# A change to a kernel

A Trainium2 kernel in Tile. Each change is traced through the code before it is run; then its result is given, and at the end why.

## The inputs

From the reference program:

~~~python
kernel_name = 'mk_adj_resnorm_d2_adj_256_572df4'
def setup_inputs(seed: int = 0):
    np.random.seed(seed)
    _w = jnp.asarray
    def _rec_inputs():
        import jax
        import jax.numpy as jnp
        _gk = jax.random.key(seed)
        x = -0.0002928 + 1 * jax.random.normal(jax.random.fold_in(_gk, 1), (16, 1024, 256), jnp.float32)
        _a = jax.random.bernoulli(jax.random.fold_in(_gk, 2), 0.015625, (1024, 1024))
        _a = jnp.logical_or(_a, jnp.swapaxes(_a, -1, -2))
        _a = jnp.logical_or(_a, jnp.eye(1024, dtype=bool))
        _af = _a.astype(jnp.float32)
        _af = _af * jax.random.uniform(jax.random.fold_in(_gk, 3), (1024, 1024), jnp.float32, 0.05, 5.06092)
        adj = _af
        return x, adj
    x, adj = _rec_inputs()
    def _L0_gnn_setup():
        import jax, jax.numpy as jnp
        import numpy as np
        HEADS = 4
        key = jax.random.key(seed)
        k1, k2, k3 = jax.random.split(key, 3)
        B, N, C = (16, 1024, 256)
        x = jax.random.normal(k1, (B, N, C), dtype=jnp.float32)
        para = jnp.ones((1, C, 32, 32), dtype=jnp.float32)
        adj = jax.random.normal(k2, (N, N), dtype=jnp.float32)
        kv_w = jax.random.normal(k3, (C, 2 * C), dtype=jnp.float32) * 0.02
        return {'x': x, 'para': para, 'adj': adj, 'kv_w': kv_w}
    _L0_gnn_all = _L0_gnn_setup()
    _L0_gnn_in = {k: v for k, v in _L0_gnn_all.items() if k in ('para', 'kv_w', )}
    del _L0_gnn_all
    def _L1_gnn_setup():
        import jax, jax.numpy as jnp
        import numpy as np
        N = 6890
        B = 32
        IN_DIM = 256
        HID_DIM = 128
        def _make_adj(key):
            a = jax.random.uniform(key, (N, N), dtype=jnp.float32)
            a = (a < 0.001).astype(jnp.float32)
            a = jnp.maximum(a, a.T)
            deg = jnp.sum(a, axis=1, keepdims=True)
            return a / jnp.maximum(deg, 1.0)
        def _graph_conv(x, adj, w_loop, w_neigh, b):
            loop = jnp.einsum('bnd,dh->bnh', x, w_loop)
            neigh = jnp.einsum('nm,bmh->bnh', adj, jnp.einsum('bnd,dh->bnh', x, w_neigh))
            return loop + neigh + b
        key = jax.random.key(seed)
        k = jax.random.split(key, 8)
        s1 = 1.0 / np.sqrt(IN_DIM)
        s2 = 1.0 / np.sqrt(HID_DIM)
        return {'x': jax.random.normal(k[0], (B, N, IN_DIM), dtype=jnp.float32), 'adj': _make_adj(k[1]), 'w1_loop': jax.random.normal(k[2], (IN_DIM, HID_DIM), dtype=jnp.float32) * s1, 'w1_neigh': jax.random.normal(k[3], (IN_DIM, HID_DIM), dtype=jnp.float32) * s1, 'b1': jnp.zeros((HID_DIM,), dtype=jnp.float32), 'w2_loop': jax.random.normal(k[4], (HID_DIM, IN_DIM), dtype=jnp.float32) * s2, 'w2_neigh': jax.random.normal(k[5], (HID_DIM, IN_DIM), dtype=jnp.float32) * s2, 'b2': jnp.zeros((IN_DIM,), dtype=jnp.float32)}
    _L1_gnn_all = _L1_gnn_setup()
    _L1_gnn_in = {k: v for k, v in _L1_gnn_all.items() if k in ('w1_loop', 'w1_neigh', 'b1', 'w2_loop', 'w2_neigh', 'b2', )}
    del _L1_gnn_all
    return {
        "x": x,
        "adj": adj,
        "L0_gnn_para": _L0_gnn_in["para"],
        "L0_gnn_kv_w": _L0_gnn_in["kv_w"],
        "L1_gnn_w1_loop": _L1_gnn_in["w1_loop"],
        "L1_gnn_w1_neigh": _L1_gnn_in["w1_neigh"],
        "L1_gnn_b1": _L1_gnn_in["b1"],
        "L1_gnn_w2_loop": _L1_gnn_in["w2_loop"],
        "L1_gnn_w2_neigh": _L1_gnn_in["w2_neigh"],
        "L1_gnn_b2": _L1_gnn_in["b2"],
    }
~~~

## The kernel

This version passes the check below. Parts that the changes do not touch are left out, as marked.

~~~python
import math
from contextlib import ExitStack
import concourse.bass as bass
import concourse.tile as tile
from concourse import mybir
from concourse.bass import ts
from concourse.masks import make_identity
from concourse._compat import with_exitstack
F32 = mybir.dt.float32
I32 = mybir.dt.int32
AF = mybir.ActivationFunctionType
ALU = mybir.AluOpType
# ... lines 13 to 28 left out
):
    nc = tc.nc
    B, N, C = x.shape
    P = 128
    NT = N // P
    NC = C // P
    HEADS = 4
    HD = C // HEADS
    HID = w1_loop.shape[1]
    FB = 512
    NJ = N // FB
    TJ = FB // P
    EPS = 1e-5
    EPS2 = EPS / 2.25
# ... lines 43 to 46 left out
    S = 32
    NB = N // S
    LIFT = 32.0
    UNITS = [(pair, j) for pair in range(NC) for j in range(NJ)]
    Q = P // S
    const = ctx.enter_context(tc.tile_pool(name="const", bufs=1))
    xpool = ctx.enter_context(tc.tile_pool(name="xpool", bufs=3))
    work = ctx.enter_context(tc.tile_pool(name="work", bufs=1))
    small = ctx.enter_context(tc.tile_pool(name="small", bufs=4))
    psum = ctx.enter_context(tc.tile_pool(name="psum", bufs=2, space=bass.MemoryType.PSUM))
    dram = ctx.enter_context(tc.tile_pool(name="dram", bufs=2, space=bass.MemoryType.DRAM))
    def big_psum(name):
        return psum.tile([P, N], F32, tag="big", name=name, bufs=3)
    def half_psum(name):
        return big_psum(name)[:, 0:FB]
    def bank_psum(name):
        return psum.tile([P, FB], F32, tag="bank", name=name, bufs=2)
    def load_x(b, name):
        xb = xpool.tile([P, NT, C], F32, tag="x", name=f"x_{name}")
        nc.sync.dma_start(out=xb, in_=x[b].rearrange("(t p) c -> p t c", p=P))
        return xb
    def row_tile(name):
        return work.tile([P, N], F32, tag="row", name=name, bufs=ROWS)
    def load_blocked(b, name):
        tiles = []
        for cc in range(NC):
            t = row_tile(f"xB_{name}_{cc}")
# ... lines 74 to 80 left out
    x_first = xpool.tile([P, NT, C], F32, tag="x", name="x_0")
    kvw_sb = const.tile([P, NC, 2 * C], F32, name="kvw_sb")
    for t0 in range(0, NT, 2):
        nc.sync.dma_start(out=x_first[:, t0:t0 + 2, :],
                          in_=x[0, t0 * P:(t0 + 2) * P, :].rearrange("(t p) c -> p t c", p=P))
    for eng, cols in (nc.scalar, slice(0, C)), (nc.sync, slice(C, 2 * C)):
        eng.dma_start(out=kvw_sb[:, :, cols], in_=kv_w[:, cols].rearrange("(cc p) f -> p cc f", p=P))
    w1l_sb = const.tile([P, NC, HID], F32, name="w1l_sb")
    w1n_sb = const.tile([P, NC, HID], F32, name="w1n_sb")
    w2l_sb = const.tile([HID, C], F32, name="w2l_sb")
    w2n_sb = const.tile([HID, C], F32, name="w2n_sb")
# ... lines 92 to 97 stand in the diff
            a11, a21, a12, a22 = (kvw_sb[:, cc, ts(2 * k + kb, P)] for cc in range(NC) for kb in range(NC))
            s1, s2, s3, s4 = (t[:, ts(4 * k + n, P)] for n in range(4))
            nc.gpsimd.tensor_add(s1, a21, a22)
            nc.gpsimd.tensor_sub(s2, s1, a11)
            nc.gpsimd.tensor_sub(s3, a11, a21)
            nc.gpsimd.tensor_sub(s4, a12, s2)
        nc.sync.dma_start(out=kv_sums, in_=t)
        return t
    def load_weights():
        nc.sync.dma_start(out=w1l_sb, in_=w1_loop.rearrange("(cc p) f -> p cc f", p=P))
        nc.sync.dma_start(out=w1n_sb, in_=w1_neigh.rearrange("(cc p) f -> p cc f", p=P))
        nc.sync.dma_start(out=w2l_sb, in_=w2_loop)
        nc.sync.dma_start(out=w2n_sb, in_=w2_neigh)
        nc.sync.dma_start(out=b1_sb, in_=b1.rearrange("(p o) -> p o", o=1))
        nc.sync.dma_start(out=b2_sb, in_=b2.rearrange("(o f) -> o f", o=1).to_broadcast([P, C]))
        for w in (w2l_sb, w2n_sb, b2_sb):
# ... lines 114 to 119 stand in the diff
    nc.gpsimd.memset(neg_half, -0.5)
    ones_sb = const.tile([P, 1], F32, name="ones_sb")
    nc.gpsimd.memset(ones_sb, 1.0)
    fold = const.tile([P, Q, S], F32, name="fold")
    nc.vector.tensor_reduce(fold[:, 0, :], ident.rearrange("p (i k) -> p k i", k=S), AX.X, ALU.add)
    for a in range(1, Q):
        nc.vector.tensor_copy(fold[:, a, :], fold[:, 0, :])
    c_sums = const.tile([P, S + NT], F32, name="c_sums")
# ... lines 128 to 133 left out
    far_adj = {n: dram.tile([2, P, N], F32, tag=f"adj_{n}", name=f"adjT_{n}", bufs=1)
               for n in (*QUARTERS.values(), 1, 2, 3, 4)}
    def fetch(n, name):
        rows = []
        for h in range(2):
            rows.append(row_tile(f"adj_{n}_{name}_{h}"))
            nc.sync.dma_start(out=rows[h], in_=far_adj[n][h])
        return rows
    def store(n, rows):
        for h in range(2):
            nc.sync.dma_start(out=far_adj[n][h], in_=rows[h])
    def of_rows(rows, k):
        return rows[k // 2][:, ts(k % 2, FB)]
# ... lines 147 to 150 left out
    def adj_sums(quarters, k):
        w11, w12, w21, w22 = (of_rows(quarters[ij], k) for ij in QUARTERS)
        t13, t24 = (row_tile(f"adjT_{n}_{k}") for n in (13, 24))
        t = {1: t13[:, 0:FB], 3: t13[:, FB:N], 2: t24[:, 0:FB], 4: t24[:, FB:N]}
# ... lines 155 to 160 left out
    def adj_blocked(mt):
        t = row_tile(f"adjB_{mt}")
# ... lines 163 to 167 left out
    def channel_major(blocked, name):
        dst = work.tile([P, NC, N], F32, tag="xT", name=name, bufs=2)
        for cc in range(NC):
            nc.vector.transpose(dst[:, cc, :], blocked[cc])
        return dst
    def prepare_first(xb):
        xT = work.tile([P, NC, N], F32, tag="xT", name="xT_0", bufs=2)
        pts = [[half_psum(f"xT_ps_0_{cc}") for cc in range(NC)], [bank_psum(f"xT_ps_1_{cc}") for cc in range(NC)]]
        for j in range(NJ):
# ... lines 177 to 179 left out
            for cc in range(NC):
                (nc.vector.tensor_copy if cc else nc.scalar.copy)(xT[:, cc, ts(j, FB)], pts[j][cc])
        return xT
    def first_sums(xb):
        c_col = small.tile([P, NT], F32, tag="c_col", name="c_col_0", bufs=1)
        for j in range(NJ):
            rows = slice(j * TJ, (j + 1) * TJ)
# ... lines 187 to 195 left out
    def fold_sums(part, name, psum_tile=bank_psum):
        pm = psum_tile(f"{name}_ps")
        nc.tensor.matmul(pm[:, 0:NB], fold.rearrange("p a k -> p (a k)"), part[:, 0, :], start=True, stop=True)
        return pm[:, 0:NB]
    def join(part):
        nc.vector.tensor_add(part[:, 0, :], part[:, 0, :], part[:, 1, :])
    class NodeSums:
# ... lines 203 to 209 left out
        def turn(self):
            self.turned = small.tile([P, S], F32, tag="mean", name=f"c_turned_{self.name}", bufs=2)
            nc.vector.transpose(self.turned, self.square)
        def line(self):
            self.nodes = dram.tile([1, N], F32, tag="line", name=f"line_{self.name}")
            dst = self.nodes.rearrange("o (t a r) -> a (o t) r", a=Q, r=S)
            for a in range(Q):
                nc.sync.dma_start(out=dst[a], in_=self.turned[a * S:a * S + NT, :])
        def row(self):
            self.q.c_row = work.tile([P, N], F32, tag="c_row", name=f"c_row_{self.name}")
            nc.sync.dma_start(out=self.q.c_row, in_=self.nodes.to_broadcast([P, N]))
        def all(self):
            self.turn()
            self.line()
            self.row()
    def statistics(mv, xb, ts_, name):
        for t in ts_:
            st = small.tile([P, nc.vector.BN_STATS_DIM], F32, tag="st", name=f"st_{name}_{t}")
            nc.vector.bn_stats(st, xb[:, t, :])
            nc.vector.bn_aggr(mv[:, t, :], st)
    def reciprocal_deviation(mv, name, eps, count=NT):
        rstd = small.tile([P, NT], F32, tag="rstd", name=f"rstd_{name}", bufs=2)[:, 0:count]
        nc.vector.tensor_scalar_add(rstd, mv[:, :, 1], eps)
        nc.gpsimd.tensor_tensor(rstd, rstd, neg_half[:, 0:count], ALU.pow)
        return rstd
    def normalize(mv, rstd, xb, count=NT):
        for t in range(count):
            nc.vector.tensor_scalar(xb[:, t, :], xb[:, t, :], mv[:, t, 0:1], rstd[:, t:t + 1],
                                    op0=ALU.subtract, op1=ALU.mult)
    def layernorm(xb, name):
        mv = small.tile([P, NT, 2], F32, tag="mv", name=f"mv_{name}", bufs=2)
        statistics(mv, xb, range(NT), name)
        normalize(mv, reciprocal_deviation(mv, name, EPS), xb)
    def by_node(t):
        return t.rearrange("p (bn r) -> p bn r", r=S)
    class BlockedNorm:
        def __init__(self, xB, sums, name):
            self.xB, self.sums, self.name = xB, sums, name
        def mean(self):
            mean = small.tile([P, NB], F32, tag="mean", name=f"mean1_{self.name}", bufs=2)
            nc.vector.tensor_scalar_mul(mean, fold_sums(self.sums, f"sum1_{self.name}"), 1.0 / C)
            for cc in range(NC):
                x_cc = by_node(self.xB[cc])
                nc.vector.tensor_sub(x_cc, x_cc, mean.unsqueeze(2).to_broadcast([P, NB, S]))
        def squares(self):
            self.sq = [row_tile(f"sq_{self.name}_{cc}") for cc in range(NC)]
            for cc in range(NC):
                nc.scalar.activation(self.sq[cc], self.xB[cc], AF.Square)
        def sum_squares(self):
            self.part = small.tile([P, NC, NB], F32, tag="part", name=f"sq_part_{self.name}", bufs=2)
# ... lines 260 to 268 stand in the diff
            for cc in range(NC):
                x_cc = by_node(self.xB[cc])
                nc.vector.tensor_mul(x_cc, x_cc, self.rstd.unsqueeze(2).to_broadcast([P, NB, S]))
        def spread(self):
            self.x1T = channel_major(self.xB, f"x1T_{self.name}")
            self.nodes = nodes = dram.tile([N, C], F32, tag="x1d", name=f"x1d_{self.name}", bufs=3)
            for cc in range(NC):
                for a in range(Q):
                    c0 = cc * P + a * S
                    nc.sync.dma_start(out=nodes[:, c0:c0 + S].rearrange("(bn k) r -> k bn r", k=S),
                                      in_=by_node(self.xB[cc][a * S:(a + 1) * S, :]))
    def keys(b, xT, between=lambda: None):
        kT = work.tile([P, NC, N], F32, tag="kT", name=f"kT_{b}")
        for kb in range(NC):
            pk = big_psum(f"k_ps_{b}_{kb}")
            for j in range(NJ):
                if kb == 1 and j == 1:
                    between()
# ... lines 287 to 289 left out
            nc.scalar.copy(kT[:, kb, :], pk)
        return kT
    def value_group(b, v, xT, g, copy):
        per = FB // C
        pv = bank_psum(f"v_ps_{b}_{g}")
        for i in range(per):
            for cc in range(NC):
                nc.tensor.matmul(pv[:, ts(i, C)], xT[:, cc, ts(g * per + i, P)], kvw_sb[:, cc, C:2 * C],
                                 start=(cc == 0), stop=(cc == NC - 1))
        copy(v[:, g * per:(g + 1) * per, :], pv.rearrange("p (i c) -> p i c", c=C))
    def values(b, xT, copy=nc.scalar.copy, groups=NT * C // FB):
        v = work.tile([P, NT, C], F32, tag="v", name=f"v_{b}")
        for g in range(groups):
            value_group(b, v, xT, g, copy)
        return v
    class KeysValues:
# ... lines 306 to 310 left out
        def first_sums(self):
            w11, w12, w21, w22 = (self.xT[:, cc, ts(j, FB)] for cc in range(NC) for j in range(NJ))
            t13, t24 = (row_tile(f"K_{self.b}_{k}") for k in range(2))
            t1, t3, t2, t4 = t13[:, 0:FB], t13[:, FB:N], t24[:, 0:FB], t24[:, FB:N]
            nc.vector.tensor_sub(t1, w12, w11)
            nc.vector.tensor_sub(t2, w22, t1)
            self.w = {1: w11, 2: w21, 3: w22, 4: t4, 5: t1, 6: t2, 7: t3}
# ... lines 318 to 322 left out
        def load(self, t=None):
            if t is None:
                t = row_tile(f"kv_sums_{self.b}")
                nc.sync.dma_start(out=t, in_=kv_sums)
            self.a = []
            for k in range(2):
                a11, a21, a12, a22 = (kvw_sb[:, cc, ts(2 * k + kb, P)] for cc in range(NC) for kb in range(NC))
                s1, s2, s3, s4 = (t[:, ts(4 * k + n, P)] for n in range(4))
                self.a.append({1: a11, 2: a12, 3: s4, 4: a22, 5: s1, 6: s2, 7: s3})
        def key(self, n, dst, again=False):
            nc.tensor.matmul(dst, self.a[0][n], self.w[n], start=not again, stop=True, skip_group_check=again)
        def value(self, n, dst, again=False):
# ... lines 335 to 337 left out
        def run(self, between=lambda: None, later=lambda: None):
            self.start()
            self.middle(between, later)
            return self.end()
        def start(self):
# ... lines 343 to 345 left out
            def copies(name):
                s12, s34 = (row_tile(f"{name}snap_{b}_{k}") for k in range(2))
                return s12[:, 0:FB], s12[:, FB:N], s34[:, 0:FB], s34[:, FB:N]
            self.ksnap, self.vsnap = copies("k"), copies("v")
            p1, y1 = self.ksnap[0], self.vsnap[0]
# ... lines 351 to 364 left out
        def middle(self, between, later, sixth=lambda: None, seventh=lambda: None, third=None,
                   copies=(nc.scalar.copy,) * 3):
            b, kT, block, tiles = self.b, self.kT, self.block, self.tiles
            add = nc.vector.tensor_add
            (_, u1, u3, p7), (_, z1, z3, y7) = self.ksnap, self.vsnap
            k_first, v_first = self.k_first, self.v_first
            copy = copies[0]
# ... lines 372 to 376 left out
            copy = copies[1]
# ... lines 378 to 388 left out
            copy = copies[2]
            later()
            def lower():
                add(kT[:, 1, FB:N], u3, p7)
                add(block(1, 1), tiles(z3), tiles(y7))
# ... lines 394 to 403 left out
        def end(self):
            add = nc.vector.tensor_add
# ... lines 406 to 410 left out
    class Queries:
# ... lines 412 to 427 left out
        def likeness(self, t):
            wg = row_tile(f"wg_{self.b}_{t}")
            nc.scalar.activation(wg, self.c_row, AF.Abs, bias=self.c_col[:, t:t + 1], scale=-1.0)
            nc.scalar.activation(wg, wg, AF.Tanh, scale=-0.5 / C)
            self.wg[t] = wg
# ... lines 433 to 449 left out
    class FastQueries(Queries):
# ... lines 451 to 455 left out
        def left(self, eng):
            s12, s34 = (row_tile(f"S_{self.b}_{k}").rearrange("p (s t c) -> p s t c", s=2, c=P) for k in range(2))
            eng.tensor_add(s12[:, 0], self.block(1, 0), self.block(1, 1))
            eng.tensor_sub(s12[:, 1], s12[:, 0], self.block(0, 0))
            eng.tensor_sub(s34[:, 0], self.block(0, 0), self.block(1, 0))
            eng.tensor_sub(s34[:, 1], self.block(0, 1), s12[:, 1])
            self.S = [s12[:, 0], s12[:, 1], s34[:, 0], s34[:, 1]]
        def right(self, k):
# ... lines 464 to 468 left out
            t4 = self.t4[:, ts(k % 2, FB)]
# ... lines 470 to 478 left out
        def step(self, k, halfway=None, at=7):
# ... lines 480 to 485 left out
            t12, t4 = self.T.pop(k)
# ... lines 487 to 495 left out
        def end(self, between, aside):
# ... lines 497 to 500 left out
            add = nc.vector.tensor_add
            p1 = row_tile(f"P1_{self.b}")[:, h0]
# ... lines 503 to 514 left out
        def scale(self):
# ... lines 516 to 518 left out
    class Attention:
# ... lines 520 to 524 left out
        def scores(self, u, first=None, summed=True):
            b, (pair, j) = self.b, UNITS[u]
            self.pr[u] = prs = []
            for mt in range(NT):
# ... lines 529 to 535 left out
                for s in range(2):
                    rows = slice(s * HD, (s + 1) * HD)
# ... lines 538 to 558 left out
        def partial(self, u):
# ... lines 560 to 562 left out
            if u % 2 == 0:
                self.part = small.tile([P, 2, N // S], F32, tag="den_part", name=f"den_part_{b}_{u}", bufs=2)
# ... lines 565 to 569 left out
        def outputs(self, u, psum_tile=bank_psum, turned=True):
# ... lines 571 to 586 left out
        def add(self, *units):
            b, half = self.b, FB // S
            u0, n = units[0], len(units)
            pd = bank_psum(f"den_ps_{b}_{u0}")
            den = pd[:, 0:2 * half * n]
            part = [self.parts.pop(u) for u in units][0]
            nc.tensor.matmul(den, fold.rearrange("p a k -> p (a k)"),
                             part[:, u0 % 2:u0 % 2 + n, :].rearrange("p u k -> p (u k)"), start=True, stop=True)
            den = den.rearrange("p (u s h) -> p u s h", u=n, s=2)
            rden = self.rden[:, u0 * half:(u0 + n) * half].rearrange("p (u h) -> p u h", u=n)
            for s in range(2):
                rows = slice(s * HD, (s + 1) * HD)
                nc.vector.reciprocal(rden[rows], den[rows, :, s, :])
            for k, u in enumerate(units):
                pair, j = UNITS[u]
                o = by_node(self.o.pop(u))
                nc.vector.tensor_mul(o, o, rden[:, k, :].unsqueeze(2).to_broadcast([P, half, S]))
                dst = by_node(self.xB[pair][:, ts(j, FB)])
                nc.vector.tensor_add(dst, dst, o)
                nc.vector.tensor_reduce(self.sums[:, pair, ts(j, half)], dst, AX.X, ALU.add)
            if u == len(UNITS) - 1:
                join(self.sums)
# ... lines 609 to 612 left out
    def safe_attention(b, xb, qT, kT, v):
        for pair in range(NC):
            for j in range(NJ):
                pav = bank_psum(f"zav_{b}_{pair}_{j}")
                den = small.tile([P, TJ, 2], F32, tag="den", name=f"zden_{b}_{pair}_{j}", bufs=2)
                for s in range(2):
                    rows = slice(s * HD, (s + 1) * HD)
# ... lines 620 to 635 left out
                        pT = work.tile([P, FB], F32, tag="row", name=f"zpT_{b}_{pair}_{j}_{s}_{mt}", bufs=ROWS)
# ... lines 637 to 653 left out
    def blocked_of(xb, name):
        tiles = []
        for cc in range(NC):
            t = row_tile(f"x1B_{name}_{cc}")
            dst = t.rearrange("p (t i r) -> p t i r", i=Q, r=S)
# ... lines 659 to 664 left out
    class GraphConv:
# ... lines 666 to 670 left out
        def inner(self):
            b, xT = self.b, self.xT
            p1 = big_psum(f"t1_ps_{b}")
# ... lines 674 to 679 left out
        def loop(self, ph, j, start=False, again=False):
            for cc in range(NC):
                nc.tensor.matmul(ph, w1l_sb[:, cc, :], self.xT[:, cc, ts(j, FB)],
                                 start=(start and cc == 0), stop=False, skip_group_check=again)
        def relu(self, j, src):
            if j == 0:
                self.h1T = row_tile(f"h1T_{self.b}")
            nc.scalar.activation(self.h1T[:, ts(j, FB)], src, AF.Relu, bias=b1_sb, scale=1.0 / LIFT)
        def first(self, quarters, between=None):
            for j in range(NJ):
                ph = half_psum(f"h1_ps_{self.b}_{j}")
                self.loop(ph, j, start=True)
                for mt in range(NT):
                    if (j, mt) == (0, TJ) and between:
                        between()
                    nc.tensor.matmul(ph, self.t1[:, mt, :], adj_block(mt // TJ, j, mt % TJ, quarters),
                                     start=False, stop=(mt == NT - 1))
                self.relu(j, ph)
        def turn_blocks(self):
            h1B = row_tile(f"h1B_{self.b}")
            nc.vector.transpose(h1B, self.h1T)
            self.h1d = dram.tile([N, HID], F32, tag="h1d", name=f"h1d_{self.b}", bufs=2)
# ... lines 702 to 704 left out
        def load_h1(self):
            self.h1 = row_tile(f"h1_{self.b}")
            nc.sync.dma_start(out=self.h1.rearrange("p (t f) -> p t f", f=HID),
                              in_=self.h1d.rearrange("(t p) f -> p t f", p=P))
        def turn(self, j):
            if j == 0:
                self.h1 = row_tile(f"h1_{self.b}")
            pt = half_psum(f"h1n_ps_{self.b}_{j}")
            for i in range(TJ):
                nc.tensor.transpose(pt[:, ts(i, P)], self.h1T[:, ts(j * TJ + i, P)], ident)
            nc.scalar.copy(self.h1[:, ts(j, FB)], pt)
# ... lines 716 to 719 left out
        def second(self, quarters, between=None):
            self.uT = row_tile(f"uT_{self.b}")
            self.pu = [bank_psum(f"u_ps_{self.b}_{j}") for j in range(NJ)]
            for j, pu in enumerate(self.pu):
                self.neighbours(j, pu, range(TJ), quarters)
                if j and between:
                    between()
                self.neighbours(j, pu, range(TJ, NT), quarters)
                nc.scalar.copy(self.uT[:, ts(j, FB)], pu)
        def outer(self, g, per, p2, onto=False):
            for i in range(per):
                t = g * per + i
                first = not onto and i % (FB // C) == 0
                nc.tensor.matmul(p2[:, ts(i, C)], self.uT[:, ts(t, P)], w2n_sb, start=first, stop=False,
                                 skip_group_check=not first)
                nc.tensor.matmul(p2[:, ts(i, C)], self.h1T[:, ts(t, P)], w2l_sb, start=False, stop=True,
                                 skip_group_check=not first)
        def residual(self, g, per, p2):
            z = row_tile(f"z_{self.b}_{g}")[:, 0:per * C].rearrange("p (i c) -> p i c", c=C)
            nc.vector.tensor_add(z, p2.rearrange("p (i c) -> p i c", c=C),
                                 b2_sb.unsqueeze(1).to_broadcast([P, per, C]))
            rows = self.x[:, g * per:(g + 1) * per, :]
            nc.vector.scalar_tensor_tensor(rows, z, 0.0, rows, op0=ALU.max, op1=ALU.add)
        def last(self):
            per = N // C
            filled = []
            for g in range(NT // per):
                p2 = big_psum(f"h2_ps_{self.b}_{g}")
                self.outer(g, per, p2)
# ... lines 749 to 757 stand in the diff
            nc.sync.dma_start(out=dst.rearrange("(t p) c -> p t c", p=P), in_=self.x)
        def finish_aside(self, dst):
            shift = small.tile([P, NT], F32, tag="shift", name=f"shift_{self.b}", bufs=1)
            nc.vector.scalar_tensor_tensor(shift, self.mv[:, :, 0], -1.0, self.rstd, op0=ALU.mult, op1=ALU.mult)
            for t in range(NT):
                nc.scalar.activation(self.x[:, t, :], self.x[:, t, :], AF.Identity, bias=shift[:, t:t + 1],
                                     scale=self.rstd[:, t:t + 1])
            nc.sync.dma_start(out=dst.rearrange("(t p) c -> p t c", p=P), in_=self.x)
        def ending(self, dst, quarters, aside, filled):
            def bias(bank, *tiles):
                banks[tiles] = bank[:, 0:len(tiles) * C]
                for i, t in enumerate(tiles):
                    banks[t] = bank[:, ts(i, C)]
                bank = bank[:, 0:len(tiles) * C].rearrange("p (i c) -> p i c", c=C)
                nc.scalar.copy(bank, b2_sb.unsqueeze(1).to_broadcast([P, len(tiles), C]))
            def products(*tiles):
                for t in tiles:
                    nc.tensor.matmul(banks[t], self.uT[:, ts(t, P)], w2n_sb, start=False, stop=False,
                                     skip_group_check=True)
                    nc.tensor.matmul(banks[t], self.h1T[:, ts(t, P)], w2l_sb, start=False, stop=True,
                                     skip_group_check=True)
            def deviations(*tiles):
                n, rows = len(tiles), self.x[:, tiles[0]:tiles[-1] + 1, :]
                e = small.tile([P, 4 * per], F32, tag="mv_e", name=f"mv_e_{tiles[0]}", bufs=3)
                mv = e[:, 0:2 * n].rearrange("p (t s) -> p t s", s=2)
                rstd, shift = (e[:, (2 + k) * per:(2 + k) * per + n] for k in range(2))
                sums = banks[tiles[0]] if n == 1 else banks[tiles]
                nc.vector.scalar_tensor_tensor(rows, sums.rearrange("p (i c) -> p i c", c=C), 0.0, rows,
                                               op0=ALU.max, op1=ALU.add)
                statistics(mv, rows, range(n), f"e{tiles[0]}")
                nc.vector.tensor_scalar_add(rstd, mv[:, :, 1], EPS2)
                nc.gpsimd.tensor_tensor(rstd, rstd, neg_half[:, 0:n], ALU.pow)
                return tiles, mv, rstd, shift
            def leave(tiles, mv, rstd, shift):
                nc.vector.tensor_scalar_mul(shift, mv[:, :, 0], -1.0)
                nc.gpsimd.tensor_mul(shift, shift, rstd)
                for i, t in enumerate(tiles):
                    nc.scalar.activation(self.x[:, t, :], self.x[:, t, :], AF.Identity, bias=shift[:, i:i + 1],
                                         scale=rstd[:, i:i + 1])
                t0, n = tiles[0], len(tiles)
                nc.sync.dma_start(out=dst[t0 * P:(t0 + n) * P, :].rearrange("(t p) c -> p t c", p=P),
                                  in_=self.x[:, t0:t0 + n, :])
            per = FB // C
            banks, first = {}, []
            def half():
                bias(self.pu[0], 0, 1)
                bias(filled[1], 2, 3)
                bias(filled[0], 4, 5)
                aside()
                products(0, 1)
                first.append(deviations(0, 1))
                products(2)
                first.append(deviations(2))
            self.second(quarters, half)
            bias(self.pu[1], 6)
            bias(self.pu[0], 7)
            for stats in first:
# ... lines 815 to 825 left out
            _, mv, rstd, _ = deviations(7)
            normalize(mv, rstd, self.x[:, 7:8, :], 1)
            nc.sync.dma_start(out=dst[7 * P:8 * P, :], in_=self.x[:, 7, :])
    class Joined:
        def __init__(self, c1, c2):
            self.c1, self.c2, self.b = c1, c2, c1.b
            self.far = {}
        def fetch(self, *names):
            for n in names:
                self.far[n] = fetch(n, self.b)
        def left(self, eng):
            t1 = [self.c1.t1[:, j * TJ:(j + 1) * TJ, :] for j in range(2)]
            h1 = [self.c2.h1[:, ts(j, FB)].rearrange("p (t f) -> p t f", f=HID) for j in range(2)]
            s12, s34 = (row_tile(f"R_{self.b}_{k}").rearrange("p (s t f) -> p s t f", s=2, f=HID) for k in range(2))
            eng.tensor_add(s12[:, 0], h1[0], h1[1])
            eng.tensor_sub(s12[:, 1], s12[:, 0], t1[0])
# ... lines 842 to 855 stand in the diff
            first, third, second = (half_psum(f"hu_ps_{b}_{i}") for i in range(3))
            s12, s34 = (row_tile(f"snap_{b}_{k}") for k in range(2))
            p1, u1, u3, p7 = s12[:, 0:FB], s12[:, FB:N], s34[:, 0:FB], s34[:, FB:N]
            c1.loop(third, 0, start=True)
            self.product(1, first, start=True)
            nc.scalar.copy(p1, first)
            turn_to(1)
# ... lines 863 to 868 stand in the diff
            turn_to(6)
            self.product(7, second, start=True)
            nc.scalar.copy(p7, second)
            turn_to(7)
            self.product(5, first, again=True)
            nc.scalar.copy(u3, first)
# ... lines 875 to 886 stand in the diff
        for _ in range(16):
            nc.tensor.transpose(idle[:, 0:P], ident, ident)
        xT = prepare_first(x_first)
        q = Queries(0, x_first)
        for t in range(NT):
            q.load(t)
        kv = KeysValues(0, xT)
        kv.first_sums()
# ... lines 895 to 898 left out
        tiles = {mt: adj_blocked(mt) for mt in (0, TJ, 1)}
        load_weights()
        def first_weights():
            q.c_row, q.c_col = first_row(c_col), c_col
            q.likeness(0)
        kv.start()
        kv.middle(lambda: None, lambda: None, lambda: (first_weights(), kv.second_sums(), q.likeness(1)),
                  lambda: q.times_adj(0), lambda: q.times_adj(1), (nc.scalar.copy, nc.vector.tensor_copy, nc.vector.tensor_copy))
# ... lines 907 to 909 left out
        def turn_adj(mts):
            for mt in mts:
                i, k = mt // TJ, mt % TJ
                src = tiles.pop(mt)
                for j in range(NJ):
                    if k % 2 == 0:
                        quarters[i, j].append(row_tile(f"adjT_{i}{j}_{k // 2}"))
                    nc.vector.transpose(adj_block(i, j, k, quarters), src[:, ts(j, FB)])
# ... lines 918 to 931 left out
        for b in range(B):
            more = b + 1 < B
            att = Attention(b, xB, qT, kT, v)
            c1, c2, c3 = (convs.get(b - k) for k in (1, 2, 3))
            both = Joined(c1, c2) if c2 else None
            if c1 and more:
                xb, blocked = coming
            if c2:
                c2.load_h1()
            if more:
                q = (FastQueries if c1 else Queries)(b + 1, xb)
# ... lines 943 to 946 left out
            def weigh_first():
# ... lines 948 to 950 left out
            def two_units(pair, before_first=lambda: None, before_second=lambda: None):
                u = NJ * pair
                att.outputs(u, half_psum, turned=False)
                before_first()
                att.turn(u)
                att.outputs(u + 1, turned=False)
                before_second()
                att.turn(u + 1)
            if more and not c1:
                att.both_scores(0)
                NodeSums(q, xb, str(b + 1)).all()
                two_units(0)
                att.both_scores(1)
# ... lines 964 to 967 left out
            elif more and not both:
                att.scores(0)
                att.outputs(0)
                NodeSums(q, xb, str(b + 1)).all()
                kv = KeysValues(b + 1, channel_major(blocked, f"xT_{b + 1}"))
                att.scores(1)
                kv.sums()
                att.add(0)
                att.outputs(1)
                for t in (0, TJ):
                    q.load(t)
                c1.inner()
                q.left(nc.gpsimd)
                for t in (0, TJ):
                    q.likeness(t)
                for ij, n in QUARTERS.items():
                    store(n, quarters[ij])
                c1.first(quarters, lambda: (att.add(1), adj_sums(quarters, 1), adj_sums(quarters, 2), weigh_first()))
                c1.turn_blocks()
                att.scores(2)
                att.outputs(2)
                for t in (1, TJ + 1):
                    q.load(t)
                    q.likeness(t)
                    q.times_adj(t)
                att.scores(3)
                for t in (2, TJ + 2, 3, TJ + 3):
                    q.load(t)
                for t in (2, TJ + 2, 3, TJ + 3):
                    q.likeness(t)
                q.right(1)
                att.add(2)
                att.outputs(3)
            elif more:
                att.both_scores(0, summed=False)
                nodes = NodeSums(q, xb, str(b + 1))
                att.collect(1, 1, 2, 3)
                nodes.turn()
                att.collect(1, *range(4, NT))
                att.partial(1)
                both.fetch("00", "10")
                c2.load_x()
# ... lines 1010 to 1015 stand in the diff
                nodes.line()
                both.fetch(1)
                nodes.row()
                for t in (0, TJ):
                    q.load(t)
# ... lines 1021 to 1033 stand in the diff
                for t in order:
                    q.load(t)
                for t in order:
                    q.likeness(t)
                def weigh_second():
                    q.times_adj(1)
                    q.times_adj(TJ + 1)
                    q.right(1)
                two_units(1, before_second=weigh_second)
            else:
                att.both_scores(0)
                two_units(0)
                att.both_scores(1)
                two_units(1, before_second=lambda: att.add(0, 1))
            norm = BlockedNorm(xB, att.sums, str(b))
            if more and not c1:
# ... lines 1050 to 1052 left out
                for t in range(3, NT):
                    q.likeness(t)
# ... lines 1055 to 1058 left out
                att.add(0, 1)
                q.step(1)
                q.times_adj(5)
                att.add(2, 3)
                att.watch()
# ... lines 1064 to 1071 left out
                norm.mean()
                norm.squares()
                norm.sum_squares()
                q.step(5)
                q.step(6)
                norm.variance()
                kv.sums()
                kv.load()
                xB = load_blocked(b + 1, f"a{b + 1}")
                q.step(7)
                qT = q.end()
                load_next()
                kT, v = kv.run(later=lambda: (norm.scale(), norm.spread(), turn_adj((2, 3))))
                turn_adj((5, 6, 7))
# ... lines 1086 to 1091 stand in the diff
                q.load_para()
                kv.load()
                q.step(3)
                qT = q.end(norm.sum_squares, norm.squares)
                xB = load_blocked(b + 1, f"a{b + 1}")
                load_next()
                kT, v = kv.run(norm.variance, q.scale)
                att.watch()
                if not c2:
                    adj_sums(quarters, 3)
                norm.scale()
                norm.spread()
            else:
                c2.load_x()
                both.fetch("00", "10", 2, 3)
                c1.inner()
# ... lines 1108 to 1116 stand in the diff
        both = Joined(c1, c2)
        both.fetch("00", "10", 2, 3, 1, 4, "11")
        quarters = fetch_quarters("e", both.far)
        c2.load_x()
        c1.inner()
        both.left(nc.vector)
        c4.moments()
        c4.finish(out[B - 4])
        c1.load_x()
        both.run({2: (c3.moments,), 7: (lambda: c3.finish(out[B - 3]),), 4: (lambda: c1.turn(0),)})
        filled = c2.last()
        c1.turn(1)
        c2.moments()
        c1.ending(out[B - 1], quarters, lambda: c2.finish_aside(out[B - 2]), filled)
    with tc.manual_schedule():
        run()
    good = small.tile([P, 2], F32, tag="good", name="good", bufs=1)
    ext = small.tile([P, 2], F32, tag="ext", name="ext", bufs=1)
# ... lines 1135 to 1139 left out
    pn = bank_psum("good_ps")
    nc.tensor.matmul(pn[0:1, 0:1], good[:, 0:1], ones_sb, start=True, stop=True)
    n_good = small.tile([1, 1], I32, tag="n_good", name="n_good", bufs=1)
    nc.vector.tensor_copy(n_good, pn[0:1, 0:1])
    count = nc.values_load(n_good[0:1, 0:1])
    with tc.If(count < P):
        with tc.For_i(0, B, 1) as b:
# ... lines 1147 to 1161 left out
            conv.first(quarters)
            for j in range(NJ):
                conv.turn(j)
            conv.second(quarters)
            conv.last()
            conv.moments()
            conv.finish(out[b])
# ... lines 1169 to 1191 left out
~~~

## The check

Each version is built for the chip and then run in the instruction-level simulator with its race detector on. The run must end, and the outputs must be finite and agree with the reference within bounds. A version can fail by a data race, a semaphore race, a deadlock, NaN or inf, wrong values, a read of memory that it has not written, or a refusal by the build. The simulator fills memory that was never written with NaN and refuses most reads of bytes that still belong to an earlier tile. Tile gives a tile its slot at its first write; tiles of one tag take their slots in the order in which the code first writes them, while other ready work may be reordered; a deadlock over slots is found when the kernel is built.

## Change 1, to the kernel above

~~~diff
--- before.py
+++ after.py
@@ -92,6 +92,7 @@
     b1_sb = const.tile([HID, 1], F32, name="b1_sb")
     b2_sb = const.tile([P, C], F32, name="b2_sb")
     kv_sums = dram.tile([P, N], F32, tag="kv_sums", name="kv_sums", bufs=1)
+    w2_sums = dram.tile([P, 5 * P], F32, tag="w2_sums", name="w2_sums", bufs=1)
     def sum_kv_weights():
         t = row_tile("kv_sums")
         for k in range(2):
@@ -114,6 +115,15 @@
             nc.gpsimd.tensor_scalar_mul(w, w, 1.0 / 3.0)
         for w in (w1l_sb, w1n_sb):
             nc.gpsimd.tensor_scalar_mul(w, w, LIFT)
+        t = row_tile("w2_sums")
+        (b11, b12), (b21, b22) = ((w[:, ts(0, P)], w[:, ts(1, P)]) for w in (w2n_sb, w2l_sb))
+        t1, t2, t3, t4, b2_step = (t[:, ts(n, P)] for n in range(5))
+        nc.gpsimd.tensor_sub(t1, b12, b11)
+        nc.gpsimd.tensor_sub(t2, b22, t1)
+        nc.gpsimd.tensor_sub(t3, b22, b12)
+        nc.gpsimd.tensor_sub(t4, b21, t2)
+        nc.gpsimd.tensor_sub(b2_step, b2_sb[:, ts(1, P)], b2_sb[:, ts(0, P)])
+        nc.sync.dma_start(out=w2_sums, in_=t[:, 0:5 * P])
     ident = const.tile([P, P], F32, name="ident")
     make_identity(nc, ident)
     neg_half = const.tile([P, NB], F32, name="neg_half")
@@ -260,9 +270,9 @@
             for cc in range(NC):
                 nc.vector.tensor_reduce(self.part[:, cc, :], by_node(self.sq[cc]), AX.X, ALU.add)
             join(self.part)
-        def variance(self):
+        def variance(self, psum_tile=half_psum):
             self.rstd = small.tile([P, NB], F32, tag="rstd1", name=f"rstd1_{self.name}", bufs=2)
-            nc.vector.tensor_scalar(self.rstd, fold_sums(self.part, f"sum2_{self.name}", half_psum), 1.0 / C, EPS,
+            nc.vector.tensor_scalar(self.rstd, fold_sums(self.part, f"sum2_{self.name}", psum_tile), 1.0 / C, EPS,
                                     op0=ALU.mult, op1=ALU.add)
             nc.gpsimd.tensor_tensor(self.rstd, self.rstd, neg_half, ALU.pow)
         def scale(self):
@@ -749,9 +759,63 @@
                 self.residual(g, per, p2)
                 filled.append(p2)
             return filled
+        def load_sums(self):
+            self.w2 = row_tile(f"w2_sums_{self.b}")
+            nc.sync.dma_start(out=self.w2[:, 0:5 * P], in_=w2_sums)
+            self.b2_step = self.w2[:, ts(4, P)]
+        def block_sums(self, base, lower):
+            s12, s34 = (row_tile(f"last_{self.b}_{k}") for k in range(2))
+            self.low, self.up = self.uT[:, FB:N], self.uT[:, 0:FB]
+            s1, s2, s3, s4 = s12[:, 0:FB], s12[:, FB:N], s34[:, 0:FB], s34[:, FB:N]
+            lower()
+            nc.gpsimd.tensor_add(s1, self.h1T[:, FB:N], self.low)
+            base()
+            nc.vector.tensor_sub(s2, s1, self.up)
+            nc.vector.tensor_sub(s4, self.h1T[:, 0:FB], s2)
+            nc.vector.tensor_sub(s3, self.up, self.low)
+            t1, t2, t3, t4 = (self.w2[:, ts(n, P)] for n in range(4))
+            self.factors = {1: (self.up, w2n_sb[:, ts(0, P)]), 2: (self.h1T[:, 0:FB], w2l_sb[:, ts(0, P)]),
+                            3: (s4, w2l_sb[:, ts(1, P)]), 4: (self.h1T[:, FB:N], t4), 5: (s1, t1), 6: (s2, t2), 7: (s3, t3)}
+        def seventh_part(self, n, dst, start=False):
+            a, w = self.factors[n]
+            for t in range(TJ):
+                first = start and t == 0
+                nc.tensor.matmul(dst[:, ts(t, P)], a[:, ts(t, P)], w, start=first, stop=True, skip_group_check=not first)
+        def settle(self, i, j, src):
+            rows = self.x[:, ts(i, TJ), ts(j, P)]
+            nc.vector.scalar_tensor_tensor(rows, src.rearrange("p (t c) -> p t c", c=P), 0.0, rows,
+                                           op0=ALU.max, op1=ALU.add)
+        def last_products(self, a, c):
+            name = f"h2_{self.b}"
+            d = bank_psum(f"{name}_ps")
+            snaps = [row_tile(f"{name}_{k}") for k in range(2)]
+            p1, u2, u3 = snaps[0][:, 0:FB], snaps[0][:, FB:N], snaps[1][:, 0:FB]
+            self.seventh_part(1, a)
+            nc.scalar.copy(p1, a)
+            self.seventh_part(2, d, start=True)
+            nc.vector.tensor_add(p1, p1, d)
+            self.settle(0, 0, p1)
+            self.seventh_part(6, a)
+            nc.scalar.copy(u2, a)
+            self.seventh_part(5, c)
+            self.seventh_part(7, a)
+            nc.scalar.copy(u3, a)
+            nc.vector.tensor_add(u3, u3, c)
+            self.settle(1, 1, u3)
+            def rest():
+                self.seventh_part(4, a)
+                self.settle(1, 0, a)
+                self.seventh_part(3, c)
+                nc.vector.tensor_add(u2, u2, c)
+                self.settle(0, 1, u2)
+            return rest
         def moments(self):
+            self.statistics()
+            self.deviation()
+        def statistics(self):
             self.mv = small.tile([P, NT, 2], F32, tag="mv", name=f"mv_{self.b}", bufs=2)
             statistics(self.mv, self.x, range(NT), f"g{self.b}")
+        def deviation(self):
             self.rstd = reciprocal_deviation(self.mv, f"g{self.b}", EPS2)
         def finish(self, dst):
             normalize(self.mv, self.rstd, self.x)
@@ -842,14 +906,16 @@
             eng.tensor_sub(s34[:, 0], t1[0], h1[0])
             eng.tensor_sub(s34[:, 1], t1[1], s12[:, 1])
             self.x = {1: t1[0], 2: t1[1], 3: s34[:, 1], 4: h1[1], 5: s12[:, 0], 6: s12[:, 1], 7: s34[:, 0]}
-        def product(self, n, dst, start=False, again=False):
+        def product(self, n, dst, start=False, again=False, steps=range(TJ)):
             rows = self.far[{1: "00", 2: "10", 3: "11", 4: 4, 5: 1, 6: 2, 7: 3}[n]]
-            for k in range(TJ):
+            for k in steps:
                 nc.tensor.matmul(dst, self.x[n][:, k, :], of_rows(rows, k),
                                  start=(start and k == 0), stop=(k == TJ - 1), skip_group_check=again)
-        def run(self, between=None):
+        def run(self, between=None, last=False):
             c1, c2, b = self.c1, self.c2, self.b
             between = between or {}
+            def bias(bank, row):
+                nc.scalar.copy(bank.rearrange("p (t c) -> p t c", c=P), row.unsqueeze(1).to_broadcast([P, TJ, P]))
             def turn_to(n):
                 for f in between.get(n, ()):
                     f()
@@ -863,6 +929,9 @@
             self.product(2, third)
             nc.vector.tensor_add(p1, p1, third)
             turn_to(2)
+            if last:
+                bias(third, b2_sb[:, ts(0, P)])
+                c2.load_sums()
             self.product(6, first, again=True)
             nc.scalar.copy(u1, first)
             c1.relu(0, p1)
@@ -875,12 +944,26 @@
             turn_to(5)
             self.product(4, second, again=True)
             c2.uT = row_tile(f"uT_{c2.b}")
-            nc.vector.tensor_add(c2.uT[:, 0:FB], u1, second)
-            nc.gpsimd.tensor_add(c2.uT[:, FB:N], u3, p7)
+            add_upper = lambda: nc.vector.tensor_add(c2.uT[:, 0:FB], u1, second)
+            add_lower = lambda: nc.gpsimd.tensor_add(c2.uT[:, FB:N], u3, p7)
+            if not last:
+                add_upper()
+                add_lower()
+                turn_to(4)
+                c1.loop(first, 1, again=True)
+                self.product(3, first, again=True)
+                c1.relu(1, first)
+                turn_to(3)
+                return
+            c2.block_sums(add_upper, add_lower)
+            bias(second, c2.b2_step)
             turn_to(4)
             c1.loop(first, 1, again=True)
-            self.product(3, first, again=True)
+            self.product(3, first, again=True, steps=range(0, TJ // 2))
+            rest = c2.last_products(third, second)
+            self.product(3, first, again=True, steps=range(TJ // 2, TJ))
             c1.relu(1, first)
+            rest()
             turn_to(3)
     def run():
         idle = bank_psum("idle")
@@ -1010,6 +1093,9 @@
                 def next_xT():
                     ready["xT"] = channel_major(blocked, f"xT_{b + 1}")
                 two_units(0, before_second=next_xT)
+                q.left(nc.gpsimd)
+                if c3:
+                    c3.statistics()
                 kv = KeysValues(b + 1, ready["xT"])
                 kv.sums()
                 both.fetch(2, 3)
@@ -1021,13 +1107,9 @@
                 both.fetch(4, "11")
                 c1.inner()
                 both.left(nc.gpsimd)
-                both.run({1: (lambda: q.left(nc.gpsimd),),
-                          2: (lambda: att.add(0, 1),),
-                          6: (lambda: q.likeness(0), lambda: c3 and c3.moments()),
-                          7: (lambda: q.likeness(TJ),),
-                          5: (weigh_first,),
-                          4: (lambda: c3 and c3.finish(out[b - 3]),)})
-                c2.last()
+                both.run({1: (lambda: q.likeness(0),),
+                          2: (lambda: att.add(0, 1), lambda: q.likeness(TJ), lambda: c3 and c3.deviation(), weigh_first)},
+                         last=True)
                 c1.turn_blocks()
                 att.both_scores(1)
                 order = (1, TJ + 1, 2, TJ + 2, 3, TJ + 3)
@@ -1086,6 +1168,8 @@
             elif more:
                 q.pair(2)
                 q.step(0)
+                if c3:
+                    c3.finish_aside(out[b - 3])
                 q.step(1, lambda: att.add(*((2, 3) if both else (3,))), 5)
                 q.pair(3)
                 q.step(2, norm.mean)
@@ -1108,9 +1192,8 @@
                 both.left(nc.gpsimd)
                 both.fetch(1, 4, "11")
                 both.run({1: (lambda: att.add(2, 3), att.watch), 6: (norm.mean, norm.squares, norm.sum_squares),
-                          5: (norm.variance,), 4: (norm.scale, norm.spread)})
+                          5: (lambda: norm.variance(bank_psum),), 4: (norm.scale, norm.spread)}, last=True)
                 c1.turn(0)
-                c2.last()
                 c1.turn(1)
             convs[b] = GraphConv(b, norm.x1T, norm.nodes)
         c1, c2, c3, c4 = (convs[B - k] for k in (1, 2, 3, 4))
~~~

### Trace

1. Diff, hunk by hunk.
 - Weights: new DRAM tile `w2_sums` [P, 640]. `load_weights` adds one "row" tile, five GpSimd subtractions and one store.
 - `variance` takes a `psum_tile` argument, default `half_psum`.
 - `GraphConv` gains `load_sums` (one row), `block_sums` (two rows), `seventh_part`, `settle` and `last_products` (two rows, one "bank" PSUM tile). `moments` is split into `statistics` and `deviation`.
 - `product` gains `steps`. `run` gains `last` and `bias`, which rewrites the PSUM tiles `third` and `second`.
 - Steady loop: `q.left` and `c3.statistics` move ahead of `kv.sums`. `likeness`, `weigh_first` and `deviation` move to turns 1 and 2. `c2.last()` is dropped, and `c3.finish_aside` comes after `q.step(0)`.
 - Last iteration: `norm.variance(bank_psum)`, `last=True`, no `c2.last()`.

2. Algebra. Take A11=`up`, A12=`h1T[:, 0:FB]`, A21=`low`, A22=`h1T[:, FB:N]`; B11, B12 are the halves of `w2n_sb`, B21, B22 those of `w2l_sb`. The old output is A·B plus bias.
 - `s1`=A21+A22, `s2`=s1−A11, `s3`=A11−A21, `s4`=A12−s2.
 - `t1`=B12−B11, `t2`=B22−t1, `t3`=B22−B12, `t4`=B21−t2.
 - This is Winograd's scheme with the sign of T4 reversed, so P4 is added.

3. Do the accumulators give the four blocks?
 - `a` starts at bias L, then gains P1; `p1`=L+P1. `d`=P2, so `p1`+d is C11+L, settled at (0,0).
 - `a` += P6, `u2`=L+P1+P6. `c` starts at R−L and gains P5. `a` += P7, `u3`=a; u3+c=P1+P6+P7+P5+R, which is C22, settled at (1,1).
 - `rest`: `a` += P4 gives C21+L at (1,0). `c` += P3, so u2+c=P1+P6+P5+P3+R, which is C12, at (0,1).
 All four are right. The w2 and b2 tiles are scaled by 1/3 before the subtractions, so the scale agrees.

4. Written bits. A matmul without start adds only where the bit is set. The Trainium skill's PSUM page says ScalarE writes leave the bits alone. `third` had `c1.loop(third, 0, start=True)` over 512 columns, so all its bits are set when `bias(third, ...)` runs. `second` had `self.product(7, second, start=True)` over 512 columns. Both biases are therefore added to. For `d`, t=0 starts and clears the bank; t=1..3 meet clear bits and overwrite columns 128..511. Nothing accumulates there twice. `first` has its own big slot, so no other start clears it between the two halves of product 3.

5. Are the old contents of `third` and `second` consumed before the bias? `tensor_add(p1, p1, third)` comes before `bias(third...)`. `add_upper`, which reads `second`, runs inside `block_sums` as `base()`, before `bias(second, c2.b2_step)`. Tile orders these accesses on the banks. `snap` p1 and the p1 in `last_products` are different tiles, so the names do not alias.

6. Order inside `block_sums`: `lower()` writes `uT[:, FB:N]` before `s1` reads `self.low`; `base()` writes `uT[:, 0:FB]` before `s2` reads `self.up`. `lower` is GpSimd on `u3`, `p7`, both in SBUF; `s1` too. No GpSimd operand is in PSUM. `settle` has one PSUM input at most (`a`), the other being `x`. Each VectorE add has one PSUM input. `h1T` of c2 was written in the previous iteration by its relu.

7. Product 3 in two parts: steps 0,1 then 2,3; stop only at k=3, start false. `c1.loop(first, 1, again=True)` comes before. `c1.relu(1, first)` comes after both parts. The sum is complete.

8. `w2_sums` in DRAM is 640 columns, and load and store both use `0:5 * P`. Columns 0..4 are written by the five subtractions before the store. `load_weights` runs in the prologue; the first `load_sums` is at an iteration with c2. The DRAM tile is tracked, so the load waits for the store. `b2_step` is set by `load_sums` at turn 2, before its use ahead of turn 4.

9. PSUM slots: "big" has 3. Now `third` lives through the whole run. At turn 2, `first` and `third` are held and `second` has not been written, so one slot is free while `weigh_first` runs. At turn 5 in the old code `first` and `second` were held and one was free: the same count. Could something at turn 5 now find no slot? In the last iteration `norm.variance` would have: three are held. It receives `bank_psum` there, which closes it. `norm.mean` uses `fold_sums` with its bank default. `att.add` uses `bank_psum`. Turn 4's `scale` and `spread` need no PSUM. `d` is a bank tile whose last reader is the add to `p1`. `c1.turn(0)` takes a big slot after `run`, when `rest` has finished.

10. "x" slots: 3. In a steady iteration c3.x, c2.x and `xb` are held. Formerly c3.x ended at turn 4; now it ends at `finish_aside`, after `q.step(0)`. The next printed allocation is `load_next()`, after `q.step(3)` and `q.end`. So the slot is released earlier in program order. The "mv", "rstd" (two each) and "shift" (one) tiles are released within the same iteration.

11. Does c3 have statistics wherever `finish_aside` runs? c3 implies c2, hence `both`, hence the third branch, where `statistics` and `deviation` are called. `c3.x` got all four quadrants from `settle` one iteration before. At b=B−1 the else branch finishes nothing; c4=convs[B−4] gets `moments` and `finish` afterwards, and c3=convs[B−3] got its residual from the else branch's `last=True`. The final `both.run` keeps `last=False`, followed by `c2.last()`. All convolutions are covered once.

12. "row" slots. After turn 2, far "00" and "10" (four rows) are free, and `w2` takes one. At `block_sums` only "11" remains of the fourteen fetched rows, so `last_` and `h2_` (four rows) fit where the far rows were. The tighter place is before the run: `q.left` now takes S_0, S_1 before `fetch(2, 3)`, `fetch(1)`, `fetch(4, "11")`, R_0, R_1 and the snaps, where formerly it came after product 1 had released "00". That raises the live count there by two. `likeness(0)` at turn 1 takes another after "00" is released. ROWS and the attention tiles are left out, so the total cannot be formed. This remains the open risk of a slot deadlock.

13. Does `q.left` early read ready data? It reads `self.block` of `xb`; the printed code shows `xb` coming from the previous iteration, and the node sums already use it. `likeness(0)` needs `c_row`, requested by `nodes.row()`, and its column; `weigh_first` follows both likeness calls in turn 2's list. The inner lines of `FastQueries` are left out, but the call order likeness, then weigh, holds.

14. Python scope: inside method `statistics`, the bare call `statistics(self.mv, ...)` resolves to the enclosing function, since class names are not visible in methods. `steps=range(TJ)` resolves from the enclosing function.

15. Weighing: algebra, written bits, PSUM slots and x slots all close. The riskiest new access is the matmul onto the ScalarE-written bias in `third`; it is closed by `c1.loop(third, 0, start=True)` having set the bits. What remains is row pressure from the early `q.left`, which the printed lines do not show to exceed the pool. The forecast is a pass, with a slot deadlock second.

Verdict before the run: it passes the check (chance of passing: 77 in 100).

### Result

The version passed the check. It also gave the right result on a Trainium2 chip.

## Why change 1 passed

A near version deadlocked:

~~~text
DeadlockException: Deadlock detected!
Tile sum2_15_ps_12448 (needed by I-12449, InstMatmult from kernel.py::208) is waiting for a slot of tag 'big' of pool 'psum' (bufs=3); all of that tag's slots are held by hu_ps_14_0_12383, hu_ps_14_1_12384, hu_ps_14_2_12385.
If the tiles on a line above must be live at the same time, raise bufs= for their tag or give some of them another tag.
  line 1270, in kernel: with _tile.TileContext(nc) as tc:
~~~

From that version to this one:

~~~diff
--- before.py
+++ after.py
@@ -271,7 +271,7 @@
                 nc.vector.tensor_reduce(self.part[:, cc, :], by_node(self.sq[cc]), AX.X, ALU.add)
             join(self.part)
-        def variance(self):
+        def variance(self, psum_tile=half_psum):
             self.rstd = small.tile([P, NB], F32, tag="rstd1", name=f"rstd1_{self.name}", bufs=2)
-            nc.vector.tensor_scalar(self.rstd, fold_sums(self.part, f"sum2_{self.name}", half_psum), 1.0 / C, EPS,
+            nc.vector.tensor_scalar(self.rstd, fold_sums(self.part, f"sum2_{self.name}", psum_tile), 1.0 / C, EPS,
                                     op0=ALU.mult, op1=ALU.add)
             nc.gpsimd.tensor_tensor(self.rstd, self.rstd, neg_half, ALU.pow)
@@ -1193,5 +1193,5 @@
                 both.fetch(1, 4, "11")
                 both.run({1: (lambda: att.add(2, 3), att.watch), 6: (norm.mean, norm.squares, norm.sum_squares),
-                          5: (norm.variance,), 4: (norm.scale, norm.spread)}, last=True)
+                          5: (lambda: norm.variance(bank_psum),), 4: (norm.scale, norm.spread)}, last=True)
                 c1.turn(0)
                 c1.turn(1)
~~~

The tightest place is the "big" tag (`bufs=3`) in the last iteration's `both.run(..., last=True)`. The change lengthens the life of `third`. It used to end at `nc.vector.tensor_add(p1, p1, third)`; now `bias(third, b2_sb[:, ts(0, P)])` refills it, and `c2.last_products(third, second)` reads it after turn 4. At turn 5 `first`, `third` and `second` therefore hold all three slots, and each has uses still to come.

`norm.variance` runs exactly there. With `half_psum` it asks for a fourth "big" tile. That is the near version's message: `sum2_15_ps_12448`, needed by I-12449, waits while `hu_ps_14_0_12383`, `hu_ps_14_1_12384` and `hu_ps_14_2_12385` hold every slot. Those three could only be released by later instructions of the same run.

`lambda: norm.variance(bank_psum)` takes the "bank" tag instead, which has two slots. The printed earlier users within this run, the `att.add(2, 3)` sum at turn 1 and `norm.mean`'s sum at turn 6, are already read by then, and `d` in `last_products` comes later. The other `variance` calls keep the default.

The deciding rule, that a tag has `bufs` slots and a further live tile must wait, comes from the code and the message. The near version was stopped at build, so nothing of it reached a chip.

The trace in hindsight. The forecast was right. Step 9 decided it: it counted three "big" tiles held at turn 5 and closed the risk with `bank_psum`, which is the fault and cure the near version shows. Step 15 named the matmul onto the bias in `third` as the riskiest access; the near run shows only the slot risk of step 9. Step 12 left the "row" total open because ROWS is not printed; the pass shows that no slot deadlock arises there. Step 9 on `weigh_first`, step 10 on `load_next()` and step 13 on `FastQueries` rested partly on left-out lines; the pass leaves no build or simulator fault there, and the separate chip run gave the right result.

To carry over. When a change keeps a PSUM tile alive longer across a function that runs callbacks, count the live tiles of its tag at each callback and check which tag every tile allocated inside that callback uses.
